# ReLU linear layer over input, its mean and conditioning, added to input

A Trainium2 kernel in Tile, and a series of changes to it. Each change is traced through the code, then its result is given.

The kernel computes `x + relu(x·Wx + mean·Wm + cond·Wc + b)` over eight groups of 512 rows, two groups per record. The vector engine turns 32×32 blocks of `x`, and `split_hi` and `split_lo` split them into two float32r parts that feed three matmul passes into six `ps_o` banks. The terms constant over a record are weighed on the scalar engine into a single-slot `terms` tile, summed by `add_up` and `add_partitions`, and made into a bias by `bias_term`. A static loop over steps `g * J + c` issues one product per step and interleaves splitting, bias work (through the `at` table), `relu`, turning back, the residual add and the store. `tc.manual_schedule()` keeps each engine's work in the code's order, and Tile's semaphores and slot releases order the engines against each other.

## The reference

~~~python
import numpy as np
import jax
import jax.numpy as jnp
def _softmax(x, axis=-1):
    return jax.nn.softmax(x, axis=axis)
def _gelu(x):
    return jax.nn.gelu(x, approximate=True)
def _silu(x):
    return jax.nn.silu(x)
def _sigmoid(x):
    return jax.nn.sigmoid(x)
def _layernorm(x, axis=-1, eps=1e-05):
    m = jnp.mean(x, axis=axis, keepdims=True)
    v = jnp.var(x, axis=axis, keepdims=True)
    return (x - m) / jnp.sqrt(v + eps)
def _scatter_add(tgt, idx, src, axis=0):
    return tgt.at[idx].add(src)
def _segment_sum(src, seg, n):
    return jax.ops.segment_sum(src, seg, n)
kernel_name = 'mk_cond_resid_d1_seqx_r2_4806c4'
def setup_inputs(seed: int=0):
    np.random.seed(seed)
    _w = jnp.asarray
    def _rec_inputs():
        import jax
        import jax.numpy as jnp
        _rk = jax.random.key(seed)
        x = 0.000341 + 1 * jax.random.normal(jax.random.fold_in(_rk, 1), (4, 1024, 512), jnp.float32)
        _lenS = 1024 - jax.random.randint(jax.random.fold_in(_rk, 7), (4,), 0, max(1, 1024 // 4) + 1, jnp.int32)
        _lenS2 = 1024 - jax.random.randint(jax.random.fold_in(_rk, 8), (4,), 0, max(1, 1024 // 4) + 1, jnp.int32)
        cond_512 = -0.003599 + 1.01223 * jax.random.normal(jax.random.fold_in(_rk, 11), (4, 256), jnp.float32)
        return (x, cond_512)
    x, cond_512 = _rec_inputs()
    def _L0_cond_setup():
        import jax, jax.numpy as jnp
        import numpy as np
        B, L, D = (8, 1024, 512)
        key = jax.random.key(seed)
        k0, k1, k2, k3 = jax.random.split(key, 4)
        hidden0 = jax.random.normal(k0, (B, D // 2), dtype=jnp.float32)
        hidden1 = jax.random.normal(k1, (B, D // 2), dtype=jnp.float32)
        x = jax.random.normal(k2, (B, L, D), dtype=jnp.float32)
        W = jax.random.normal(k3, (3 * D, D), dtype=jnp.float32) * (1.0 / np.sqrt(3 * D))
        b = jnp.zeros((D,), dtype=jnp.float32)
        return {'hidden0': hidden0, 'hidden1': hidden1, 'x': x, 'W': W, 'b': b}
    _L0_cond_all = _L0_cond_setup()
    _L0_cond_in = {k: v for k, v in _L0_cond_all.items() if k in ('W', 'b')}
    del _L0_cond_all
    return {'x': x, 'cond_512': cond_512, 'L0_cond_W': _L0_cond_in['W'], 'L0_cond_b': _L0_cond_in['b']}
def reference(x, cond_512, L0_cond_W, L0_cond_b):
    import jax
    import jax.numpy as jnp
    def _L0_cond_ref(hidden0, hidden1, x, W, b):
        import jax, jax.numpy as jnp
        import numpy as np
        B, L, D = (8, 1024, 512)
        hidden = jnp.concatenate([hidden0, hidden1], axis=-1)
        x_mean = jnp.mean(x, axis=1, keepdims=True)
        ones_L = jnp.ones((1, L, 1), dtype=x.dtype)
        fused = jnp.concatenate([x, x_mean * ones_L, hidden[:, None, :] * ones_L], axis=-1)
        relation = jax.nn.relu(jnp.einsum('bld,do->blo', fused, W) + b)
        return relation
    x = x + _L0_cond_ref(cond_512, cond_512, x, L0_cond_W, L0_cond_b)
    return x
_drawn_inputs = setup_inputs
def setup_inputs(seed=0):
    import zlib
    import numpy as np
    out = dict(_drawn_inputs(seed))
    spreads = {'L0_cond_b': (0.0, 0.1)}
    factors = {}
    for name, (base, spread) in spreads.items():
        noise = np.random.default_rng([zlib.crc32(name.encode()), seed]).standard_normal(out[name].shape)
        drawn = base * np.exp(spread * noise) if base else spread * noise
        out[name] = jnp.asarray(drawn.astype(out[name].dtype))
    for name, factor in factors.items():
        out[name] = (out[name] * factor).astype(out[name].dtype)
    return out
~~~

## The kernel

This version passes the check below.

~~~python
from contextlib import ExitStack
import concourse.bass as bass
import concourse.tile as tile
from concourse import mybir
from concourse.masks import make_identity
from concourse._compat import with_exitstack
F32 = mybir.dt.float32
F32R = mybir.dt.float32r
BF16 = mybir.dt.bfloat16
AF = mybir.ActivationFunctionType
ALU = mybir.AluOpType
AX = mybir.AxisListType
PSUM = bass.MemoryType.PSUM
N_WARM = 11
@with_exitstack
def kernel_body(
    ctx: ExitStack,
    tc: tile.TileContext,
    x: bass.AP,
    cond: bass.AP,
    W: bass.AP,
    b: bass.AP,
    out: bass.AP,
):
    nc = tc.nc
    B, L, D = x.shape
    H = cond.shape[1]
    P = 128
    Q = 32
    NQ = P // Q
    J = D // P
    KH = H // P
    T = 512
    NB = T // Q
    GR = L // T
    NG = B * GR
    HT = T // 2
    HB = NB // 2
    NZ = 6
    LEAD = 11
    const = ctx.enter_context(tc.tile_pool(name="const", bufs=1))
    wpool = ctx.enter_context(tc.tile_pool(name="wpool", bufs=1))
    zpool = ctx.enter_context(tc.tile_pool(name="zpool", bufs=NZ))
    spool = ctx.enter_context(tc.tile_pool(name="spool", bufs=J + LEAD + 2))
    small = ctx.enter_context(tc.tile_pool(name="small", bufs=2))
    rpool = ctx.enter_context(tc.tile_pool(name="rpool", bufs=4))
    opool = ctx.enter_context(tc.tile_pool(name="opool", bufs=3))
    ps_o = ctx.enter_context(tc.tile_pool(name="ps_o", bufs=6, space=PSUM))
    ps_x = ctx.enter_context(tc.tile_pool(name="ps_x", bufs=2, space=PSUM))
    ctx.enter_context(tc.manual_schedule())
    xv = x.rearrange("r (g n t) (i d) -> (r g) i t n d", t=Q, n=NB, i=NQ)
    ov = out.rearrange("r (g n t) (i d) -> (r g) i t n d", t=Q, n=NB, i=NQ)
    Wv = W.rearrange("(s i j a) o -> s i a j o", i=NQ, j=J, a=Q)
    def quarter(i):
        return slice(i * Q, (i + 1) * Q)
    ident = const.tile([P, P], F32, name="ident")
    make_identity(nc, ident)
    zs = {}
    def load_x(g, n0=0, n1=NB, engines=(nc.sync,) * 4):
        if g not in zs:
            zs[g] = zpool.tile([P, NB, P], F32, tag="z", name=f"z{g}")
        for i in range(NQ):
            engines[i].dma_start(out=zs[g][quarter(i), n0:n1], in_=xv[g, i, :, n0:n1])
    def load_w(w, s, j0=0, j1=J, engines=(nc.sync,) * 4):
        for i in range(NQ):
            engines[i].dma_start(out=w[quarter(i), j0:j1], in_=Wv[s, i, :, j0:j1])
    both = (nc.sync, nc.sync, nc.scalar, nc.scalar)
    w_x = wpool.tile([P, J, D], F32, tag="w", name="w_x")
    w_mean = const.tile([P, J, D], F32, name="w_mean")
    load_x(0, 0, HB, both)
    load_w(w_x, 0, 0, J // 2, both)
    load_w(w_x, 0, J // 2, J)
    c_sb = const.tile([B, H], F32, name="c_sb")
    nc.gpsimd.dma_start(out=c_sb, in_=cond)
    bT = const.tile([P, J], F32, name="bT")
    for i in range(NQ):
        nc.gpsimd.dma_start(
            out=bT[quarter(i)], in_=b.rearrange("(i j a) -> i a j", i=NQ, j=J)[i]
        )
    load_x(0, HB, NB)
    load_x(1)
    load_w(w_mean, 1)
    warm = const.tile([P, T], BF16, name="warm")
    nc.vector.memset(warm, 0.0)
    ones = const.tile([P, 1], F32, name="ones")
    nc.vector.memset(ones, 1.0)
    table_warm = const.tile([P, 1], F32, name="table_warm")
    nc.scalar.activation(table_warm, ones, AF.Relu)
    pw = ps_x.tile([P, T], F32, tag="aux", name="pw")
    pt = pw[:, : KH * B].rearrange("p (h b) -> p h b", h=KH)
    cT = const.tile([P, KH, B], F32, name="cT")
    def warm_up(n):
        for _ in range(n):
            nc.tensor.matmul(
                pw[:, KH * B :], lhsT=warm[:, :P], rhs=warm[:, KH * B :], start=True, stop=True
            )
    warm_up(N_WARM - 4)
    for h in range(KH):
        nc.tensor.matmul(
            pt[:, h, :], lhsT=c_sb[:, h * P : (h + 1) * P], rhs=ident[:B, :B],
            start=True, stop=True,
        )
    warm_up(4)
    quarters = const.tile([P, NQ, Q], F32, name="quarters")
    w_hi = const.tile([P, J, D], F32R, name="w_hi")
    w_lo = const.tile([P, J, D], F32R, name="w_lo")
    def given(t):
        return t.rearrange("p (i c a) -> p c i a", i=NQ, c=J)
    def reordered(t):
        return t.rearrange("p (c i a) -> p c i a", c=J, i=NQ)
    def split_w_hi(eng, j):
        out_, in_ = reordered(w_hi[:, j, :]), given(w_x[:, j, :])
        if eng is nc.scalar:
            eng.activation(out_, in_, AF.Copy)
        else:
            eng.tensor_copy(out_, in_)
    def split_w_lo(eng, j):
        eng.tensor_tensor(
            reordered(w_lo[:, j, :]),
            given(w_x[:, j, :]),
            reordered(w_hi[:, j, :].bitcast(F32)),
            ALU.subtract,
        )
    xT, hi, lo = {}, {}, {}
    NS = GR + 1
    sums = const.tile([P, B, J, NS], F32, name="sums")
    nc.gpsimd.memset(sums, 0.0)
    def prep_tiles(g):
        hi[g], lo[g] = [], []
    def turn(g, j, t0=0, t1=T):
        if not t0:
            if g > 1:
                xT[g, j] = ps_x.tile([P, T], F32, tag="aux", name=f"xT{g}_{j}")
            elif not j:
                first = opool.tile([P, J, T], F32, tag="o", name=f"xT{g}")
                for k in range(J):
                    xT[g, k] = first[:, k, :]
            hi[g].append(spool.tile([P, T], F32R, tag="hi", name=f"hi{g}_{j}"))
            lo[g].append(spool.tile([P, T], F32R, tag="lo", name=f"lo{g}_{j}"))
        nc.vector.transpose(
            xT[g, j][:, t0:t1].rearrange("p (n t) -> p n t", t=Q),
            zs[g][:, t0 // Q : t1 // Q, j * Q : (j + 1) * Q],
        )
    def split_hi(g, j, t0=0, t1=T):
        r, s = divmod(g, GR)
        if t0:
            s = NS - 1
        nc.scalar.activation(
            hi[g][j][:, t0:t1], xT[g, j][:, t0:t1], AF.Copy,
            accum_out=sums[:, r, j, s : s + 1],
        )
    def split_lo(g, j, t0=0, t1=T):
        nc.vector.tensor_tensor(
            lo[g][j][:, t0:t1], xT[g, j][:, t0:t1], hi[g][j][:, t0:t1].bitcast(F32),
            ALU.subtract,
        )
    wc = const.tile([P, KH * D], F32, name="wc")
    parts, totals = {}, {}
    def cond_weights(eng):
        eng.tensor_tensor(wc, w_cond[:, 0, :], w_cond[:, 1, :], ALU.add)
    def weigh_cond(r):
        terms = small.tile([P, J + KH, D], F32, tag="terms", bufs=1, name=f"terms{r}")
        parts[r] = terms
        for k in range(KH):
            nc.scalar.activation(
                terms[:, J + k, :], wc[:, k * D : (k + 1) * D], AF.Copy,
                scale=cT[:, k, r : r + 1],
            )
    def total(r):
        tot = small.tile([P, J], F32, tag="tot", name=f"tot{r}")
        nc.vector.tensor_reduce(tot, sums[:, r], AX.X, ALU.add)
        nc.vector.tensor_scalar(tot, tot, 1.0 / L, None, ALU.mult)
        totals[r] = tot
    def weigh_mean(r, j0=0, j1=J):
        for j in range(j0, j1):
            nc.scalar.activation(
                parts[r][:, j, :], w_mean[:, j, :], AF.Copy, scale=totals[r][:, j : j + 1]
            )
    def add_up(r, eng):
        t = parts[r]
        eng.tensor_tensor(t[:, 0:2, :], t[:, 0:2, :], t[:, 2:4, :], ALU.add)
        eng.tensor_tensor(t[:, 0, :], t[:, 0, :], t[:, 1, :], ALU.add)
        for k in range(KH):
            eng.tensor_tensor(t[:, 0, :], t[:, 0, :], t[:, J + k, :], ALU.add)
    def add_partitions(r):
        terms = parts[r]
        turned = terms[:, 1, :]
        nc.vector.transpose(turned, terms[:, 0, :])
        s = small.tile([P, D // Q], F32, tag="s", name=f"s{r}")
        nc.vector.tensor_reduce(s, turned.rearrange("p (k a) -> p k a", a=Q), AX.X, ALU.add)
        parts[r] = s
    biases = {}
    def bias_term(r):
        pb = ps_x.tile([P, NQ, J], F32, tag="aux", name=f"pb{r}")
        nc.tensor.matmul(
            pb.rearrange("p i c -> p (i c)"), lhsT=quarters.rearrange("p i a -> p (i a)"),
            rhs=parts.pop(r), start=True, stop=True,
        )
        t = small.tile([P, J], F32, tag="bias", name=f"bias{r}")
        for i in range(NQ):
            q = quarter(i)
            nc.vector.tensor_tensor(t[q], pb[q, i, :], bT[q], ALU.add)
        biases[r] = t
    def bank(g, c):
        return ps_o.tile([P, T], F32, tag="po", name=f"po{g}_{c}")
    def passes(g):
        return ((w_hi, hi[g]), (w_lo, hi[g]), (w_hi, lo[g]))
    def product(po, g, c, t0=0, t1=T):
        n = 0
        for w, v in passes(g):
            for j in range(J):
                nc.tensor.matmul(
                    po[:, t0:t1], lhsT=w[:, j, c * P : (c + 1) * P], rhs=v[j][:, t0:t1],
                    start=(n == 0), stop=(n == 3 * J - 1),
                )
                n += 1
    def product_in_order(pos, order, t0, t1):
        for n, (w, v, j) in enumerate(order):
            for c in range(J):
                nc.tensor.matmul(
                    pos[c][:, t0:t1], lhsT=w[:, j, c * P : (c + 1) * P], rhs=v[j][:, t0:t1],
                    start=(n == 0), stop=(n == len(order) - 1),
                )
    outs, ys = {}, {}
    def relu(g, c, po, t0=0, t1=T):
        y = rpool.tile([P, T], F32, tag="y", name=f"y{g}_{c}_{t0}")
        nc.scalar.activation(
            y[:, t0:t1], po[:, t0:t1], AF.Relu, bias=biases[g // GR][:, c : c + 1]
        )
        ys[g, c, t0] = y
    def turn_back(g, c, t0=0, t1=T):
        if g not in outs:
            outs[g] = opool.tile([P, NB, P], F32, tag="o", name=f"o{g}")
        nc.vector.transpose(
            outs[g][:, t0 // Q : t1 // Q, c * Q : (c + 1) * Q],
            ys.pop((g, c, t0))[:, t0:t1].rearrange("p (n t) -> p n t", t=Q),
        )
    def add_x(eng, g, n0, n1, c=None):
        d = slice(0, P) if c is None else slice(c * Q, (c + 1) * Q)
        o = outs[g][:, n0:n1, d]
        eng.tensor_tensor(o, o, zs[g][:, n0:n1, d], ALU.add)
    def store(g, n0=0, n1=NB, engines=(nc.sync,) * 4):
        for i in range(NQ):
            engines[i].dma_start(out=ov[g, i, :, n0:n1], in_=outs[g][quarter(i), n0:n1])
    prep_tiles(0)
    prep_tiles(1)
    for j in range(J):
        turn(0, j, 0, HT)
        split_hi(0, j, 0, HT)
    split_w_hi(nc.vector, 0)
    split_w_hi(nc.scalar, 1)
    split_lo(0, 0, 0, HT)
    split_lo(0, 1, 0, HT)
    split_w_hi(nc.vector, 3)
    split_w_hi(nc.scalar, 2)
    split_lo(0, 2, 0, HT)
    split_lo(0, 3, 0, HT)
    for j in range(J):
        split_w_lo(nc.vector if j < J // 2 else nc.gpsimd, j)
    w_cond = wpool.tile([P, 2, KH * D], F32, tag="w", name="w_cond")
    nc.sync.dma_start(
        out=w_cond.rearrange("p s (h o) -> p s h o", h=KH),
        in_=W[2 * D : 3 * D].rearrange("(s h p) o -> p s h o", p=P, h=KH),
    )
    for g in range(2, NZ):
        load_x(g)
    for j in range(J):
        turn(0, j, HT, T)
        split_hi(0, j, HT, T)
    for j in range(J):
        split_lo(0, j, HT, T)
    nc.vector.tensor_copy(cT, pt)
    pos = [bank(0, c) for c in range(J)]
    product_in_order(
        pos,
        [(w_hi, hi[0], 0), (w_hi, hi[0], 1), (w_hi, lo[0], 0), (w_hi, lo[0], 1)]
        + [(w_hi, hi[0], 3), (w_hi, hi[0], 2), (w_hi, lo[0], 3), (w_hi, lo[0], 2)]
        + [(w_lo, hi[0], j) for j in range(J)],
        0, HT,
    )
    for j in range(J):
        turn(1, j)
        split_hi(1, j)
    split_lo(1, 0)
    total(0)
    for j in range(1, J):
        split_lo(1, j)
    delta = small.tile([P, Q], F32, tag="delta", bufs=1, name="delta")
    nc.vector.tensor_reduce(
        delta, ident.rearrange("p (i a) -> p a i", i=NQ), AX.X, ALU.add
    )
    nc.vector.tensor_copy(quarters, delta.unsqueeze(1).to_broadcast([P, NQ, Q]))
    product_in_order(pos, [(w, v, j) for w, v in passes(0) for j in range(J)], HT, T)
    cond_weights(nc.vector)
    kept = opool.tile([P, J, T], F32, tag="o", name="kept")
    for c in range(J):
        nc.scalar.activation(kept[:, c, :], pos[c], AF.Copy)
    weigh_cond(0)
    weigh_mean(0)
    add_up(0, nc.gpsimd)
    waiting = [(0, c, kept[:, c, :]) for c in range(J)]
    ready, turned = [], []
    todo = [(g, j) for g in range(2, NG) for j in range(J)]
    at = {2 * J - 2: [lambda: add_partitions(0)], 2 * J - 1: [lambda: bias_term(0)]}
    def split_turned(step):
        while turned:
            g, j = turned.pop(0)
            split_lo(g, j)
            if g % GR == GR - 1:
                r = g // GR
                if j == J - 1:
                    weigh_cond(r)
                    total(r)
                    weigh_mean(r, 0, J // 2)
                    at[step + 1] = [
                        lambda: weigh_mean(r, J // 2, J), lambda: add_up(r, nc.gpsimd)
                    ]
                    at[step + 4] = [lambda: add_partitions(r), lambda: bias_term(r)]
    def turn_back_ready():
        while ready:
            g, c = ready.pop(0)
            turn_back(g, c)
            if c == J - 1:
                add_x(nc.gpsimd if g % GR else nc.vector, g, 0, HB)
                add_x(nc.gpsimd, g, HB, NB)
                store(g)
                if g + NZ < NG:
                    load_x(g + NZ)
    for g in range(1, NG - 1):
        for c in range(J):
            step = g * J + c
            po = bank(g, c)
            product(po, g, c)
            fresh = []
            while waiting and waiting[0][0] // GR in biases and len(fresh) < 2:
                g1, c1, po1 = waiting.pop(0)
                relu(g1, c1, po1)
                fresh.append((g1, c1))
            new = 0
            while todo and new < 2 and todo[0][0] * J + todo[0][1] <= step + LEAD:
                g1, c1 = todo.pop(0)
                if c1 == 0:
                    prep_tiles(g1)
                turn(g1, c1)
                split_hi(g1, c1)
                split_turned(step)
                turned.append((g1, c1))
                new += 1
            if not new:
                split_turned(step)
            if step in at:
                split_turned(step)
            for f in at.pop(step, []):
                f()
            turn_back_ready()
            ready += fresh
            waiting.append((g, c, po))
    g = NG - 1
    for t0 in (0, HT):
        n0, n1 = t0 // Q, (t0 + HT) // Q
        for c in range(J):
            po = bank(g, c)
            product(po, g, c, t0, t0 + HT)
            turn_back_ready()
            for f in at.pop(g * J + c, []) if not t0 else []:
                f()
            while waiting:
                g1, c1, po1 = waiting.pop(0)
                relu(g1, c1, po1)
                turn_back_ready()
                ready.append((g1, c1))
            turn_back_ready()
            relu(g, c, po, t0, t0 + HT)
            turn_back(g, c, t0, t0 + HT)
            add_x(nc.vector if t0 and c == J - 1 else nc.gpsimd, g, n0, n1, c)
        store(g, n0, n1, (nc.sync, nc.sync, nc.sync, nc.gpsimd) if t0 else (nc.sync,) * 4)
_INS = ["x", "cond_512", "L0_cond_W", "L0_cond_b"]
_OUTS = [((4, 1024, 512), "float32")]
def kernel(**inputs):
    import numpy as _np
    import concourse.bacc as _bacc
    import concourse.tile as _tile
    from concourse import mybir as _mybir
    from concourse.bass_utils import run_bass_kernel_spmd as _run
    nc = _bacc.Bacc("TRN2", target_bir_lowering=False, num_devices=1)
    arrays, args = {}, []
    for name in _INS:
        a = _np.ascontiguousarray(inputs[name])
        arrays[f"in_{name}_dram"] = a
        args.append(nc.dram_tensor(f"in_{name}_dram", a.shape, _mybir.dt.from_np(a.dtype), kind="ExternalInput").ap())
    for i, (shape, dtype) in enumerate(_OUTS):
        dt = _mybir.dt.from_np(_np.dtype(dtype))
        args.append(nc.dram_tensor(f"out_{i}_dram", shape, dt, kind="ExternalOutput").ap())
    with _tile.TileContext(nc) as tc:
        kernel_body(tc, *args)
    r = _run(nc, [arrays], core_ids=[0])
    return r.results[0]["out_0_dram"]
~~~

## The check

Each version is built for the chip and then run in the instruction-level simulator with its race detector on. The run must end, and the outputs must be finite and agree with the reference within bounds. A version can fail by a data race (a PSUM bank conflict among them), a semaphore race, a deadlock, NaN or inf, wrong values, a read of memory that it has not written, or a refusal by the build. The simulator fills memory that was never written with NaN and refuses most reads of bytes that still belong to an earlier tile. Tile gives a tile its slot at its first write; tiles of one tag take their slots in the order in which the code first writes them, while other ready work may be reordered; a deadlock over slots is found when the kernel is built.

## Change 1, to the kernel above

~~~diff
--- before.py
+++ after.py
@@ -65,7 +65,7 @@
         for i in range(NQ):
             engines[i].dma_start(out=w[quarter(i), j0:j1], in_=Wv[s, i, :, j0:j1])
     both = (nc.sync, nc.sync, nc.scalar, nc.scalar)
-    w_x = wpool.tile([P, J, D], F32, tag="w", name="w_x")
+    w_x = const.tile([P, J, D], F32, name="w_x")
     w_mean = const.tile([P, J, D], F32, name="w_mean")
     load_x(0, 0, HB, both)
     load_w(w_x, 0, 0, J // 2, both)
@@ -80,6 +80,13 @@
     load_x(0, HB, NB)
     load_x(1)
     load_w(w_mean, 1)
+    w_cond = const.tile([P, 2, KH * D], F32, name="w_cond")
+    nc.sync.dma_start(
+        out=w_cond.rearrange("p s (h o) -> p s h o", h=KH),
+        in_=W[2 * D : 3 * D].rearrange("(s h p) o -> p s h o", p=P, h=KH),
+    )
+    for g in range(2, NZ):
+        load_x(g)
     warm = const.tile([P, T], BF16, name="warm")
     nc.vector.memset(warm, 0.0)
     ones = const.tile([P, 1], F32, name="ones")
~~~

The change moves `w_x` to `const`, adds an early `w_cond` there with its load and early `load_x` calls, and leaves the later `w_cond` tile and loads in place. Two things are to be checked: whether the second loads into `zs[2]` to `zs[5]` are ordered before every read of them, and whether all pools together still fit in an SBUF partition.

For groups 2 to 5 the first `load_x(g)` creates `zs[g]`; the second finds `g` already in `zs` and issues four more DMAs into the same tile. Tile's access history holds both sets of writes, so the second set follows the first. The first reader, `turn(2, 0)`, is issued in the loop after both, and so are all `add_x` calls on these tiles. The reads are ordered.

Per partition, `const` held `w_mean`, `w_hi` and `w_lo` at 8 KiB each, `wc` 4, `c_sb` and `warm` 1 each, `ident` and `quarters` 0.5 each: 31 KiB. `w_x` and the new `w_cond` raise it to 47. `wpool` still carries the later `w_cond`, 8 KiB. `zpool` takes 6 × 8 = 48, `spool` 17 × (2 + 2) = 68, `terms` 12, `rpool` 4 × 2 = 8. That is 191 KiB before `opool`, which asks for 3 × 8 = 24.

The Trainium skill's page "SBUF — State Buffer" leaves about 208 KiB usable. The pools need 215, so `opool` cannot be placed.

Verdict: the build refuses it.

Result: the version was refused by the build.

~~~text
ValueError: Not enough space for pool "opool" with 24 kb per partition, max_allocated=0 in MemoryType.SB. There was 16.15625 kb per partition left
  Pool allocated at kernel.py:47
  line 402, in kernel: kernel_body(tc, *args)
~~~

## Change 2, to the kernel above

~~~diff
--- before.py
+++ after.py
@@ -65,7 +65,7 @@
         for i in range(NQ):
             engines[i].dma_start(out=w[quarter(i), j0:j1], in_=Wv[s, i, :, j0:j1])
     both = (nc.sync, nc.sync, nc.scalar, nc.scalar)
-    w_x = wpool.tile([P, J, D], F32, tag="w", name="w_x")
+    w_x = const.tile([P, J, D], F32, name="w_x")
     w_mean = const.tile([P, J, D], F32, name="w_mean")
     load_x(0, 0, HB, both)
     load_w(w_x, 0, 0, J // 2, both)
@@ -80,6 +80,13 @@
     load_x(0, HB, NB)
     load_x(1)
     load_w(w_mean, 1)
+    w_cond = const.tile([P, 2, KH * D], F32, name="w_cond")
+    nc.sync.dma_start(
+        out=w_cond.rearrange("p s (h o) -> p s h o", h=KH),
+        in_=W[2 * D : 3 * D].rearrange("(s h p) o -> p s h o", p=P, h=KH),
+    )
+    for g in range(2, NZ):
+        load_x(g)
     warm = const.tile([P, T], BF16, name="warm")
     nc.vector.memset(warm, 0.0)
     ones = const.tile([P, 1], F32, name="ones")
@@ -159,8 +166,7 @@
     def cond_weights(eng):
         eng.tensor_tensor(wc, w_cond[:, 0, :], w_cond[:, 1, :], ALU.add)
     def weigh_cond(r):
-        terms = small.tile([P, J + KH, D], F32, tag="terms", bufs=1, name=f"terms{r}")
-        parts[r] = terms
+        terms = parts[r]
         for k in range(KH):
             nc.scalar.activation(
                 terms[:, J + k, :], wc[:, k * D : (k + 1) * D], AF.Copy,
@@ -171,8 +177,9 @@
         nc.vector.tensor_reduce(tot, sums[:, r], AX.X, ALU.add)
         nc.vector.tensor_scalar(tot, tot, 1.0 / L, None, ALU.mult)
         totals[r] = tot
-    def weigh_mean(r, j0=0, j1=J):
-        for j in range(j0, j1):
+    def weigh_mean(r):
+        parts[r] = small.tile([P, J + KH, D], F32, tag="terms", bufs=1, name=f"terms{r}")
+        for j in range(J):
             nc.scalar.activation(
                 parts[r][:, j, :], w_mean[:, j, :], AF.Copy, scale=totals[r][:, j : j + 1]
             )
@@ -222,6 +229,10 @@
                     start=(n == 0), stop=(n == len(order) - 1),
                 )
     outs, ys = {}, {}
+    def keep(g, c, po):
+        y = rpool.tile([P, T], F32, tag="kept", name=f"kept{g}_{c}")
+        nc.scalar.activation(y, po, AF.Copy)
+        return y
     def relu(g, c, po, t0=0, t1=T):
         y = rpool.tile([P, T], F32, tag="y", name=f"y{g}_{c}_{t0}")
         nc.scalar.activation(
@@ -257,13 +268,6 @@
     split_lo(0, 3, 0, HT)
     for j in range(J):
         split_w_lo(nc.vector if j < J // 2 else nc.gpsimd, j)
-    w_cond = wpool.tile([P, 2, KH * D], F32, tag="w", name="w_cond")
-    nc.sync.dma_start(
-        out=w_cond.rearrange("p s (h o) -> p s h o", h=KH),
-        in_=W[2 * D : 3 * D].rearrange("(s h p) o -> p s h o", p=P, h=KH),
-    )
-    for g in range(2, NZ):
-        load_x(g)
     for j in range(J):
         turn(0, j, HT, T)
         split_hi(0, j, HT, T)
@@ -292,16 +296,15 @@
     nc.vector.tensor_copy(quarters, delta.unsqueeze(1).to_broadcast([P, NQ, Q]))
     product_in_order(pos, [(w, v, j) for w, v in passes(0) for j in range(J)], HT, T)
     cond_weights(nc.vector)
-    kept = opool.tile([P, J, T], F32, tag="o", name="kept")
-    for c in range(J):
-        nc.scalar.activation(kept[:, c, :], pos[c], AF.Copy)
+    weigh_mean(0)
+    kept = [keep(0, c, pos[c]) for c in range(J)]
     weigh_cond(0)
-    weigh_mean(0)
     add_up(0, nc.gpsimd)
-    waiting = [(0, c, kept[:, c, :]) for c in range(J)]
+    waiting = [(0, c, kept[c]) for c in range(J)]
+    in_sbuf = {(0, c) for c in range(J)}
     ready, turned = [], []
     todo = [(g, j) for g in range(2, NG) for j in range(J)]
-    at = {2 * J - 2: [lambda: add_partitions(0)], 2 * J - 1: [lambda: bias_term(0)]}
+    at = {2 * J - 1: [lambda: add_partitions(0), lambda: bias_term(0)]}
     def split_turned(step):
         while turned:
             g, j = turned.pop(0)
@@ -309,19 +312,17 @@
             if g % GR == GR - 1:
                 r = g // GR
                 if j == J - 1:
+                    total(r)
+                    weigh_mean(r)
                     weigh_cond(r)
-                    total(r)
-                    weigh_mean(r, 0, J // 2)
-                    at[step + 1] = [
-                        lambda: weigh_mean(r, J // 2, J), lambda: add_up(r, nc.gpsimd)
-                    ]
-                    at[step + 4] = [lambda: add_partitions(r), lambda: bias_term(r)]
+                    add_up(r, nc.gpsimd)
+                    at[step + 5] = [lambda: add_partitions(r), lambda: bias_term(r)]
     def turn_back_ready():
         while ready:
             g, c = ready.pop(0)
             turn_back(g, c)
             if c == J - 1:
-                add_x(nc.gpsimd if g % GR else nc.vector, g, 0, HB)
+                add_x(nc.gpsimd, g, 0, HB)
                 add_x(nc.gpsimd, g, HB, NB)
                 store(g)
                 if g + NZ < NG:
@@ -354,6 +355,11 @@
                 f()
             turn_back_ready()
             ready += fresh
+            held = [n for n, (g1, c1, po1) in enumerate(waiting) if not (g1, c1) in in_sbuf]
+            if len(held) > 4:
+                g1, c1, po1 = waiting[held[0]]
+                waiting[held[0]] = (g1, c1, keep(g1, c1, po1))
+                in_sbuf.add((g1, c1))
             waiting.append((g, c, po))
     g = NG - 1
     for t0 in (0, HT):
~~~

The change moves `w_x` and `w_cond` to `const` with earlier loads, lets `weigh_mean` create `terms`, and copies waiting banks to SBUF through a new `kept` tag in `rpool`. Two things are to be checked: whether the pools, with `spool` and `opool` at their old depths, fit in an SBUF partition, and whether `parts[r]` exists before every `weigh_cond(r)`.

Per partition, `const` held 31 KiB of large tiles: `w_mean`, `w_hi`, `w_lo` at 8 each, `wc` 4, `c_sb` and `warm` 1 each, `ident` and `quarters` 0.5 each. `w_x` and `w_cond` now add 16, giving 47. `wpool` is left without a tile. `zpool` takes 6 × 8 = 48. `spool` keeps `bufs=J + LEAD + 2`, 17 slots of a 2 KiB `hi` and a 2 KiB `lo`, so 68. `terms` takes 12. `rpool` has two tags of four 2 KiB tiles, `y` and `kept`, so 16.

These come to 191 KiB. `opool` keeps `bufs=3` and asks for 3 × 8 = 24 more. The total of 215 KiB exceeds the roughly 208 KiB usable on trn2, so at most about 17 KiB remain where 24 are asked, and the pool cannot be placed.

`weigh_mean(r)` sets `parts[r]`, and both before the loop and in `split_turned` it is called before `weigh_cond(r)`. That order holds; the build ends on space.

Verdict: the build refuses it.

Result: the version was refused by the build.

~~~text
ValueError: Not enough space for pool "opool" with 24 kb per partition, max_allocated=0 in MemoryType.SB. There was 16.15625 kb per partition left
  Pool allocated at kernel.py:47
  line 401, in kernel: kernel_body(tc, *args)
~~~

## Change 3, to the kernel above

~~~diff
--- before.py
+++ after.py
@@ -39,12 +39,11 @@
     NZ = 6
     LEAD = 11
     const = ctx.enter_context(tc.tile_pool(name="const", bufs=1))
-    wpool = ctx.enter_context(tc.tile_pool(name="wpool", bufs=1))
     zpool = ctx.enter_context(tc.tile_pool(name="zpool", bufs=NZ))
-    spool = ctx.enter_context(tc.tile_pool(name="spool", bufs=J + LEAD + 2))
+    spool = ctx.enter_context(tc.tile_pool(name="spool", bufs=J + LEAD))
     small = ctx.enter_context(tc.tile_pool(name="small", bufs=2))
     rpool = ctx.enter_context(tc.tile_pool(name="rpool", bufs=4))
-    opool = ctx.enter_context(tc.tile_pool(name="opool", bufs=3))
+    opool = ctx.enter_context(tc.tile_pool(name="opool", bufs=2))
     ps_o = ctx.enter_context(tc.tile_pool(name="ps_o", bufs=6, space=PSUM))
     ps_x = ctx.enter_context(tc.tile_pool(name="ps_x", bufs=2, space=PSUM))
     ctx.enter_context(tc.manual_schedule())
@@ -65,7 +64,7 @@
         for i in range(NQ):
             engines[i].dma_start(out=w[quarter(i), j0:j1], in_=Wv[s, i, :, j0:j1])
     both = (nc.sync, nc.sync, nc.scalar, nc.scalar)
-    w_x = wpool.tile([P, J, D], F32, tag="w", name="w_x")
+    w_x = const.tile([P, J, D], F32, name="w_x")
     w_mean = const.tile([P, J, D], F32, name="w_mean")
     load_x(0, 0, HB, both)
     load_w(w_x, 0, 0, J // 2, both)
@@ -80,6 +79,13 @@
     load_x(0, HB, NB)
     load_x(1)
     load_w(w_mean, 1)
+    w_cond = const.tile([P, 2, KH * D], F32, name="w_cond")
+    nc.sync.dma_start(
+        out=w_cond.rearrange("p s (h o) -> p s h o", h=KH),
+        in_=W[2 * D : 3 * D].rearrange("(s h p) o -> p s h o", p=P, h=KH),
+    )
+    for g in range(2, NZ):
+        load_x(g)
     warm = const.tile([P, T], BF16, name="warm")
     nc.vector.memset(warm, 0.0)
     ones = const.tile([P, 1], F32, name="ones")
@@ -159,8 +165,7 @@
     def cond_weights(eng):
         eng.tensor_tensor(wc, w_cond[:, 0, :], w_cond[:, 1, :], ALU.add)
     def weigh_cond(r):
-        terms = small.tile([P, J + KH, D], F32, tag="terms", bufs=1, name=f"terms{r}")
-        parts[r] = terms
+        terms = parts[r]
         for k in range(KH):
             nc.scalar.activation(
                 terms[:, J + k, :], wc[:, k * D : (k + 1) * D], AF.Copy,
@@ -171,8 +176,9 @@
         nc.vector.tensor_reduce(tot, sums[:, r], AX.X, ALU.add)
         nc.vector.tensor_scalar(tot, tot, 1.0 / L, None, ALU.mult)
         totals[r] = tot
-    def weigh_mean(r, j0=0, j1=J):
-        for j in range(j0, j1):
+    def weigh_mean(r):
+        parts[r] = small.tile([P, J + KH, D], F32, tag="terms", bufs=1, name=f"terms{r}")
+        for j in range(J):
             nc.scalar.activation(
                 parts[r][:, j, :], w_mean[:, j, :], AF.Copy, scale=totals[r][:, j : j + 1]
             )
@@ -222,6 +228,10 @@
                     start=(n == 0), stop=(n == len(order) - 1),
                 )
     outs, ys = {}, {}
+    def keep(g, c, po):
+        y = rpool.tile([P, T], F32, tag="kept", name=f"kept{g}_{c}")
+        nc.scalar.activation(y, po, AF.Copy)
+        return y
     def relu(g, c, po, t0=0, t1=T):
         y = rpool.tile([P, T], F32, tag="y", name=f"y{g}_{c}_{t0}")
         nc.scalar.activation(
@@ -257,13 +267,6 @@
     split_lo(0, 3, 0, HT)
     for j in range(J):
         split_w_lo(nc.vector if j < J // 2 else nc.gpsimd, j)
-    w_cond = wpool.tile([P, 2, KH * D], F32, tag="w", name="w_cond")
-    nc.sync.dma_start(
-        out=w_cond.rearrange("p s (h o) -> p s h o", h=KH),
-        in_=W[2 * D : 3 * D].rearrange("(s h p) o -> p s h o", p=P, h=KH),
-    )
-    for g in range(2, NZ):
-        load_x(g)
     for j in range(J):
         turn(0, j, HT, T)
         split_hi(0, j, HT, T)
@@ -292,16 +295,15 @@
     nc.vector.tensor_copy(quarters, delta.unsqueeze(1).to_broadcast([P, NQ, Q]))
     product_in_order(pos, [(w, v, j) for w, v in passes(0) for j in range(J)], HT, T)
     cond_weights(nc.vector)
-    kept = opool.tile([P, J, T], F32, tag="o", name="kept")
-    for c in range(J):
-        nc.scalar.activation(kept[:, c, :], pos[c], AF.Copy)
+    weigh_mean(0)
+    kept = [keep(0, c, pos[c]) for c in range(J)]
     weigh_cond(0)
-    weigh_mean(0)
     add_up(0, nc.gpsimd)
-    waiting = [(0, c, kept[:, c, :]) for c in range(J)]
+    waiting = [(0, c, kept[c]) for c in range(J)]
+    in_sbuf = {(0, c) for c in range(J)}
     ready, turned = [], []
     todo = [(g, j) for g in range(2, NG) for j in range(J)]
-    at = {2 * J - 2: [lambda: add_partitions(0)], 2 * J - 1: [lambda: bias_term(0)]}
+    at = {2 * J - 1: [lambda: add_partitions(0), lambda: bias_term(0)]}
     def split_turned(step):
         while turned:
             g, j = turned.pop(0)
@@ -309,19 +311,17 @@
             if g % GR == GR - 1:
                 r = g // GR
                 if j == J - 1:
+                    total(r)
+                    weigh_mean(r)
                     weigh_cond(r)
-                    total(r)
-                    weigh_mean(r, 0, J // 2)
-                    at[step + 1] = [
-                        lambda: weigh_mean(r, J // 2, J), lambda: add_up(r, nc.gpsimd)
-                    ]
-                    at[step + 4] = [lambda: add_partitions(r), lambda: bias_term(r)]
+                    add_up(r, nc.gpsimd)
+                    at[step + 5] = [lambda: add_partitions(r), lambda: bias_term(r)]
     def turn_back_ready():
         while ready:
             g, c = ready.pop(0)
             turn_back(g, c)
             if c == J - 1:
-                add_x(nc.gpsimd if g % GR else nc.vector, g, 0, HB)
+                add_x(nc.gpsimd, g, 0, HB)
                 add_x(nc.gpsimd, g, HB, NB)
                 store(g)
                 if g + NZ < NG:
@@ -354,6 +354,11 @@
                 f()
             turn_back_ready()
             ready += fresh
+            held = [n for n, (g1, c1, po1) in enumerate(waiting) if not (g1, c1) in in_sbuf]
+            if len(held) > 4:
+                g1, c1, po1 = waiting[held[0]]
+                waiting[held[0]] = (g1, c1, keep(g1, c1, po1))
+                in_sbuf.add((g1, c1))
             waiting.append((g, c, po))
     g = NG - 1
     for t0 in (0, HT):
~~~

The change moves `w_x` and `w_cond` to `const` with earlier loads, shrinks `spool` and `opool`, reorders the bias work, and copies waiting banks into a `kept` tag. Two things are to be checked: whether `spool` at `J + LEAD` and `opool` at two slots free a slot for every first write, and whether `terms` of one record is released by `add_partitions` without waiting on the next record's `weigh_mean`.

Number the `hi` and `lo` tiles k = 4g + j. Tile k reuses the slot of tile k − 15, and the loop writes it no earlier than step k − 11. For j below 3, tile k − 15 belongs to group g − 4, last read at step 4g − 13, before step 4g − 11. For j = 3 it belongs to group g − 3, last read at step 4g − 9, before step 4g − 8. In tag `o`, the two `xT` tiles finish before the loop, and `outs[g]` needs only `store(g - 2)`, issued earlier. The pools sum to about 200 KiB, under 208.

`weigh_mean(1)` is issued at step 7 and `weigh_mean(2)` at step 12, each shortly before `add_partitions(0)` or `add_partitions(1)` in the same step. Ahead of `add_partitions(0)` on the vector engine stand `split_lo(3, 3)` and `total(1)`; they need `split_hi(3, 3)`, which precedes `weigh_mean(1)` on the scalar engine. Column (5,3) stands the same way to `weigh_mean(2)`. `weigh_mean(3)` at step 21 follows `add_partitions(2)` at step 17. `weigh_cond` writes into the same `parts[r]`.

Verdict: it passes the check.

Result: the version passed the check.

## Change 4, to the kernel above

~~~diff
--- before.py
+++ after.py
@@ -80,6 +80,13 @@
     load_x(0, HB, NB)
     load_x(1)
     load_w(w_mean, 1)
+    w_cond = const.tile([P, 2, KH * D], F32, name="w_cond")
+    nc.sync.dma_start(
+        out=w_cond.rearrange("p s (h o) -> p s h o", h=KH),
+        in_=W[2 * D : 3 * D].rearrange("(s h p) o -> p s h o", p=P, h=KH),
+    )
+    for g in range(2, NZ):
+        load_x(g)
     warm = const.tile([P, T], BF16, name="warm")
     nc.vector.memset(warm, 0.0)
     ones = const.tile([P, 1], F32, name="ones")
~~~

The change adds a `w_cond` tile in `const` with its load and early `load_x` calls for groups 2 to 5, while the later `wpool` tile and the later loads remain. Two things are to be checked: whether the extra tile leaves the pools within an SBUF partition, and whether the repeated loads into `zs[g]` finish before `turn` and `add_x` read those tiles.

Per partition, `const` holds `w_mean`, `w_hi`, `w_lo` at 8 KiB each, `wc` 4, `c_sb` and `warm` 1 each, `ident` and `quarters` 0.5 each, 31 in all; the added `w_cond` makes 39. `wpool` stays at 8, because `w_x` and the later `w_cond` share tag `w`. `zpool` is 48, `spool` 17 × 4 = 68, `terms` 12, `rpool` 8, `opool` 24. The sum is 207 KiB. The remaining tiles (`bT`, `ones`, `table_warm`, `cT`, `sums`, `tot`, `s`, `bias`, `delta`) stay under 1 KiB even when padded to 32 bytes, so the pools fit in 208 KiB.

The early `load_x(g)` calls create `zs[2]` to `zs[5]`, which with `z0` and `z1` fill six of six `zpool` slots. The later calls find `zs[g]` and write the same tile with the same rows; Tile orders a write after a write. `turn` and `add_x` on these groups are issued after both and wait for them. `cond_weights` reads the name `w_cond` when called, which is the loaded `wpool` tile.

Verdict: it passes the check.

Result: the version passed the check.

## Change 5, on top of change 3

~~~diff
--- before.py
+++ after.py
@@ -127,11 +127,14 @@
             reordered(w_hi[:, j, :].bitcast(F32)),
             ALU.subtract,
         )
-    xT, hi, lo = {}, {}, {}
+    xT, hi, lo, sums = {}, {}, {}, {}
     NS = GR + 1
-    sums = const.tile([P, B, J, NS], F32, name="sums")
-    nc.gpsimd.memset(sums, 0.0)
     def prep_tiles(g):
+        r, s = divmod(g, GR)
+        if s == 0:
+            sums[r] = small.tile([P, J, NS], F32, tag="sums", name=f"sums{r}")
+            if r:
+                nc.gpsimd.memset(sums[r], 0.0)
         hi[g], lo[g] = [], []
     def turn(g, j, t0=0, t1=T):
         if not t0:
@@ -153,7 +156,7 @@
             s = NS - 1
         nc.scalar.activation(
             hi[g][j][:, t0:t1], xT[g, j][:, t0:t1], AF.Copy,
-            accum_out=sums[:, r, j, s : s + 1],
+            accum_out=sums[r][:, j, s : s + 1],
         )
     def split_lo(g, j, t0=0, t1=T):
         nc.vector.tensor_tensor(
@@ -165,19 +168,19 @@
     def cond_weights(eng):
         eng.tensor_tensor(wc, w_cond[:, 0, :], w_cond[:, 1, :], ALU.add)
     def weigh_cond(r):
-        terms = parts[r]
+        terms = small.tile([P, J + KH, D], F32, tag="terms", bufs=1, name=f"terms{r}")
         for k in range(KH):
             nc.scalar.activation(
                 terms[:, J + k, :], wc[:, k * D : (k + 1) * D], AF.Copy,
                 scale=cT[:, k, r : r + 1],
             )
+        parts[r] = terms
     def total(r):
         tot = small.tile([P, J], F32, tag="tot", name=f"tot{r}")
-        nc.vector.tensor_reduce(tot, sums[:, r], AX.X, ALU.add)
+        nc.vector.tensor_reduce(tot, sums[r], AX.X, ALU.add)
         nc.vector.tensor_scalar(tot, tot, 1.0 / L, None, ALU.mult)
         totals[r] = tot
     def weigh_mean(r):
-        parts[r] = small.tile([P, J + KH, D], F32, tag="terms", bufs=1, name=f"terms{r}")
         for j in range(J):
             nc.scalar.activation(
                 parts[r][:, j, :], w_mean[:, j, :], AF.Copy, scale=totals[r][:, j : j + 1]
@@ -294,16 +297,17 @@
     )
     nc.vector.tensor_copy(quarters, delta.unsqueeze(1).to_broadcast([P, NQ, Q]))
     product_in_order(pos, [(w, v, j) for w, v in passes(0) for j in range(J)], HT, T)
-    cond_weights(nc.vector)
-    weigh_mean(0)
     kept = [keep(0, c, pos[c]) for c in range(J)]
-    weigh_cond(0)
-    add_up(0, nc.gpsimd)
     waiting = [(0, c, kept[c]) for c in range(J)]
     in_sbuf = {(0, c) for c in range(J)}
     ready, turned = [], []
     todo = [(g, j) for g in range(2, NG) for j in range(J)]
-    at = {2 * J - 1: [lambda: add_partitions(0), lambda: bias_term(0)]}
+    at = {
+        J: [lambda: cond_weights(nc.gpsimd)],
+        J + 1: [lambda: weigh_cond(0), lambda: weigh_mean(0)],
+        J + 2: [lambda: add_up(0, nc.vector), lambda: add_partitions(0)],
+        J + 3: [lambda: bias_term(0)],
+    }
     def split_turned(step):
         while turned:
             g, j = turned.pop(0)
@@ -312,10 +316,13 @@
                 r = g // GR
                 if j == J - 1:
                     total(r)
-                    weigh_mean(r)
-                    weigh_cond(r)
-                    add_up(r, nc.gpsimd)
-                    at[step + 5] = [lambda: add_partitions(r), lambda: bias_term(r)]
+                    eng, n = (nc.vector, 0) if r == 1 else (nc.gpsimd, 3)
+                    at.setdefault(step + 1, []).extend(
+                        [lambda: weigh_cond(r), lambda: weigh_mean(r)]
+                    )
+                    at.setdefault(step + 2, []).append(lambda: add_up(r, eng))
+                    at.setdefault(step + 2 + n, []).append(lambda: add_partitions(r))
+                    at.setdefault(step + 3 + n, []).append(lambda: bias_term(r))
     def turn_back_ready():
         while ready:
             g, c = ready.pop(0)
~~~

The change makes `sums` a per-record tile, zeroed only for `r > 0`, lets `weigh_cond` create `terms`, and spreads the bias work over steps through `at`. Two things are to be checked: whether `split_hi` writes every column of `sums[0]` before `total(0)` reads it, and whether each `weigh_cond(r)` can take the single `terms` slot after `add_partitions(r - 1)` and before `weigh_mean(r)`.

`sums[0]` is [P, J, NS], four columns of three entries, without a memset. `split_hi(0, j, 0, HT)` writes entry 0, `split_hi(0, j, HT, T)` sets `s = NS - 1` and writes entry 2, and `split_hi(1, j)` writes entry 1. With j from 0 to 3 that is 12 of 12, all issued before `total(0)`, whose reduce Tile orders after them. Later records write entries 0 and 1, and the memset supplies entry 2. Two `sums` slots suffice: `sums[2]` is first written at step 8, after `total(0)`, and `sums[3]` at step 13, after `total(1)` at step 7.

`weigh_cond(0)` to `weigh_cond(3)` run at steps 5, 8, 14 and 22, each followed in its list by `weigh_mean` of that record. `add_partitions(0)` to `add_partitions(2)` run at steps 6, 9 and 18. Each release is therefore queued before the next first write of `terms`.

`bias_term(3)` at step 27 leaves four columns for the tail, where every `relu` of theirs is followed by `turn_back_ready` and every `relu` of group 7 by its own `turn_back`, so four `y` slots are enough.

Verdict: it passes the check.

Result: the version passed the check.

## Change 6, on top of change 5

~~~diff
--- before.py
+++ after.py
@@ -167,13 +167,14 @@
     parts, totals = {}, {}
     def cond_weights(eng):
         eng.tensor_tensor(wc, w_cond[:, 0, :], w_cond[:, 1, :], ALU.add)
-    def weigh_cond(r):
+    def weigh_cond(r, eng):
         terms = small.tile([P, J + KH, D], F32, tag="terms", bufs=1, name=f"terms{r}")
         for k in range(KH):
             nc.scalar.activation(
                 terms[:, J + k, :], wc[:, k * D : (k + 1) * D], AF.Copy,
                 scale=cT[:, k, r : r + 1],
             )
+        eng.tensor_tensor(terms[:, J, :], terms[:, J, :], terms[:, J + 1, :], ALU.add)
         parts[r] = terms
     def total(r):
         tot = small.tile([P, J], F32, tag="tot", name=f"tot{r}")
@@ -189,8 +190,7 @@
         t = parts[r]
         eng.tensor_tensor(t[:, 0:2, :], t[:, 0:2, :], t[:, 2:4, :], ALU.add)
         eng.tensor_tensor(t[:, 0, :], t[:, 0, :], t[:, 1, :], ALU.add)
-        for k in range(KH):
-            eng.tensor_tensor(t[:, 0, :], t[:, 0, :], t[:, J + k, :], ALU.add)
+        eng.tensor_tensor(t[:, 0, :], t[:, 0, :], t[:, J, :], ALU.add)
     def add_partitions(r):
         terms = parts[r]
         turned = terms[:, 1, :]
@@ -304,7 +304,7 @@
     todo = [(g, j) for g in range(2, NG) for j in range(J)]
     at = {
         J: [lambda: cond_weights(nc.gpsimd)],
-        J + 1: [lambda: weigh_cond(0), lambda: weigh_mean(0)],
+        J + 1: [lambda: weigh_cond(0, nc.vector), lambda: weigh_mean(0)],
         J + 2: [lambda: add_up(0, nc.vector), lambda: add_partitions(0)],
         J + 3: [lambda: bias_term(0)],
     }
@@ -314,15 +314,15 @@
             split_lo(g, j)
             if g % GR == GR - 1:
                 r = g // GR
-                if j == J - 1:
+                if j == 0:
+                    weigh_cond(r, nc.vector if r == 1 else nc.gpsimd)
+                elif j == J - 1:
                     total(r)
+                    at.setdefault(step + 1, []).append(lambda r=r: weigh_mean(r))
                     eng, n = (nc.vector, 0) if r == 1 else (nc.gpsimd, 3)
-                    at.setdefault(step + 1, []).extend(
-                        [lambda: weigh_cond(r), lambda: weigh_mean(r)]
-                    )
-                    at.setdefault(step + 2, []).append(lambda: add_up(r, eng))
-                    at.setdefault(step + 2 + n, []).append(lambda: add_partitions(r))
-                    at.setdefault(step + 3 + n, []).append(lambda: bias_term(r))
+                    at.setdefault(step + 2, []).append(lambda r=r, eng=eng: add_up(r, eng))
+                    at.setdefault(step + 2 + n, []).append(lambda r=r: add_partitions(r))
+                    at.setdefault(step + 3 + n, []).append(lambda r=r: bias_term(r))
     def turn_back_ready():
         while ready:
             g, c = ready.pop(0)
@@ -355,8 +355,6 @@
                 new += 1
             if not new:
                 split_turned(step)
-            if step in at:
-                split_turned(step)
             for f in at.pop(step, []):
                 f()
             turn_back_ready()
@@ -379,9 +377,7 @@
             while waiting:
                 g1, c1, po1 = waiting.pop(0)
                 relu(g1, c1, po1)
-                turn_back_ready()
                 ready.append((g1, c1))
-            turn_back_ready()
             relu(g, c, po, t0, t0 + HT)
             turn_back(g, c, t0, t0 + HT)
             add_x(nc.vector if t0 and c == J - 1 else nc.gpsimd, g, n0, n1, c)
~~~

The change adds the two conditioning terms inside `weigh_cond`, issues it at column 0 of a record's last group, and drops the extra `split_turned` call and two tail `turn_back_ready` calls. Two things are to be checked: whether `weigh_cond(r)` and its add can get the `terms` slot without blocking `add_partitions(r - 1)`, and whether four `y` slots cover the tail's `relu` calls.

`at` still holds `add_up(0, nc.vector)` and `add_partitions(0)` under key 6, run after the step's turns. In step 6, turning (3,1) makes `split_turned` split (3,0). With `if j == 0:` that issues `weigh_cond(1, nc.vector)`: two scalar activations that first write record 1's `terms`, then a vector `tensor_tensor` that reads them. Only afterwards does key 6 put `add_partitions(0)` on the vector queue.

`terms` has one slot, and record 0 holds it until `add_partitions(0)` has read it. The activations of `weigh_cond(1)` wait for that slot. The vector add waits for the activations. `add_up(0, nc.vector)` and `add_partitions(0)` are behind that add on a strict FIFO queue. The slot is never released, and the circle is closed at step 6.

The `y` slots hide a second fault. `bias_term(3)` falls at the end of step 27, so four `relu` calls of group 6 fill all four slots, and `turn_back` of (7,0) is queued ahead of theirs. That lies in the tail, which the blocked queues of step 6 never reach.

Verdict: it deadlocks.

Result: the version deadlocked.

~~~text
DeadlockException: Deadlock detected!
Tile terms1_431 (needed by I-432, InstActivation from kernel.py::173) is waiting for a slot of tag 'terms' of pool 'small' (bufs=1); all of that tag's slots are held by terms0_398.
If the tiles on a line above must be live at the same time, raise bufs= for their tag or give some of them another tag.
  line 402, in kernel: with _tile.TileContext(nc) as tc:
~~~

## Change 7, on top of change 5

~~~diff
--- before.py
+++ after.py
@@ -167,13 +167,14 @@
     parts, totals = {}, {}
     def cond_weights(eng):
         eng.tensor_tensor(wc, w_cond[:, 0, :], w_cond[:, 1, :], ALU.add)
-    def weigh_cond(r):
+    def weigh_cond(r, eng):
         terms = small.tile([P, J + KH, D], F32, tag="terms", bufs=1, name=f"terms{r}")
         for k in range(KH):
             nc.scalar.activation(
                 terms[:, J + k, :], wc[:, k * D : (k + 1) * D], AF.Copy,
                 scale=cT[:, k, r : r + 1],
             )
+        eng.tensor_tensor(terms[:, J, :], terms[:, J, :], terms[:, J + 1, :], ALU.add)
         parts[r] = terms
     def total(r):
         tot = small.tile([P, J], F32, tag="tot", name=f"tot{r}")
@@ -189,8 +190,7 @@
         t = parts[r]
         eng.tensor_tensor(t[:, 0:2, :], t[:, 0:2, :], t[:, 2:4, :], ALU.add)
         eng.tensor_tensor(t[:, 0, :], t[:, 0, :], t[:, 1, :], ALU.add)
-        for k in range(KH):
-            eng.tensor_tensor(t[:, 0, :], t[:, 0, :], t[:, J + k, :], ALU.add)
+        eng.tensor_tensor(t[:, 0, :], t[:, 0, :], t[:, J, :], ALU.add)
     def add_partitions(r):
         terms = parts[r]
         turned = terms[:, 1, :]
@@ -297,32 +297,32 @@
     )
     nc.vector.tensor_copy(quarters, delta.unsqueeze(1).to_broadcast([P, NQ, Q]))
     product_in_order(pos, [(w, v, j) for w, v in passes(0) for j in range(J)], HT, T)
+    cond_weights(nc.vector)
     kept = [keep(0, c, pos[c]) for c in range(J)]
+    weigh_cond(0, nc.vector)
+    weigh_mean(0)
+    add_up(0, nc.vector)
+    add_partitions(0)
     waiting = [(0, c, kept[c]) for c in range(J)]
     in_sbuf = {(0, c) for c in range(J)}
     ready, turned = [], []
     todo = [(g, j) for g in range(2, NG) for j in range(J)]
-    at = {
-        J: [lambda: cond_weights(nc.gpsimd)],
-        J + 1: [lambda: weigh_cond(0), lambda: weigh_mean(0)],
-        J + 2: [lambda: add_up(0, nc.vector), lambda: add_partitions(0)],
-        J + 3: [lambda: bias_term(0)],
-    }
+    at = {}
     def split_turned(step):
         while turned:
             g, j = turned.pop(0)
             split_lo(g, j)
             if g % GR == GR - 1:
                 r = g // GR
-                if j == J - 1:
+                if j == 0:
+                    weigh_cond(r, nc.vector if r == 1 else nc.gpsimd)
+                elif j == J - 1:
                     total(r)
+                    at.setdefault(step + 1, []).append(lambda r=r: weigh_mean(r))
                     eng, n = (nc.vector, 0) if r == 1 else (nc.gpsimd, 3)
-                    at.setdefault(step + 1, []).extend(
-                        [lambda: weigh_cond(r), lambda: weigh_mean(r)]
-                    )
-                    at.setdefault(step + 2, []).append(lambda: add_up(r, eng))
-                    at.setdefault(step + 2 + n, []).append(lambda: add_partitions(r))
-                    at.setdefault(step + 3 + n, []).append(lambda: bias_term(r))
+                    at.setdefault(step + 2, []).append(lambda r=r, eng=eng: add_up(r, eng))
+                    at.setdefault(step + 2 + n, []).append(lambda r=r: add_partitions(r))
+                    at.setdefault(step + 3 + n, []).append(lambda r=r: bias_term(r))
     def turn_back_ready():
         while ready:
             g, c = ready.pop(0)
@@ -338,6 +338,10 @@
             step = g * J + c
             po = bank(g, c)
             product(po, g, c)
+            if step == 2 * J - 1:
+                bias_term(0)
+            for f in at.pop(step, []):
+                f()
             fresh = []
             while waiting and waiting[0][0] // GR in biases and len(fresh) < 2:
                 g1, c1, po1 = waiting.pop(0)
@@ -355,10 +359,6 @@
                 new += 1
             if not new:
                 split_turned(step)
-            if step in at:
-                split_turned(step)
-            for f in at.pop(step, []):
-                f()
             turn_back_ready()
             ready += fresh
             held = [n for n, (g1, c1, po1) in enumerate(waiting) if not (g1, c1) in in_sbuf]
@@ -379,9 +379,7 @@
             while waiting:
                 g1, c1, po1 = waiting.pop(0)
                 relu(g1, c1, po1)
-                turn_back_ready()
                 ready.append((g1, c1))
-            turn_back_ready()
             relu(g, c, po, t0, t0 + HT)
             turn_back(g, c, t0, t0 + HT)
             add_x(nc.vector if t0 and c == J - 1 else nc.gpsimd, g, n0, n1, c)
~~~

The change prepares record 0's bias terms before the loop, adds the conditioning terms inside an earlier `weigh_cond`, runs `at` entries right after `product`, and drops some `split_turned` and `turn_back_ready` calls. Two things are to be checked: whether every `add_partitions(r - 1)` is issued before `weigh_cond(r)` claims the `terms` slot, and whether the tail's `relu` calls fit in four `y` slots.

`weigh_cond(0, nc.vector)` through `add_partitions(0)` are issued before the loop; `weigh_cond(1)` follows when (3,0) is split at step 6. Column (3,3) is split at step 8, so `add_partitions(1)` is under key 10. Step 10 runs its `at` entries right after `product`, then splits (5,0) and issues `weigh_cond(2)`. `total(2)` at step 13 puts `add_partitions(2)` under key 18, which runs before (7,0) is split in step 18 and issues `weigh_cond(3)`. Every last reader of `terms` is queued before the next first write. `terms[:, J, :]` holds both conditioning terms after the new add, so one add in `add_up` takes them all.

`bias_term(3)` runs at step 27 ahead of that step's `relu` calls, so (6,0) and (6,1) are done there and two columns remain. The tail's first `turn_back_ready` queues `turn_back` for those two. `y` of (6,2) and (6,3) fill the four slots, and `relu` of (7,0) takes one that an already queued `turn_back` frees. At c = 1, (6,2) and (6,3) are turned back before the next `relu`.

Verdict: it passes the check.

Result: the version passed the check.

## Change 8, on top of change 5

~~~diff
--- before.py
+++ after.py
@@ -355,8 +355,6 @@
                 new += 1
             if not new:
                 split_turned(step)
-            if step in at:
-                split_turned(step)
             for f in at.pop(step, []):
                 f()
             turn_back_ready()
@@ -379,9 +377,7 @@
             while waiting:
                 g1, c1, po1 = waiting.pop(0)
                 relu(g1, c1, po1)
-                turn_back_ready()
                 ready.append((g1, c1))
-            turn_back_ready()
             relu(g, c, po, t0, t0 + HT)
             turn_back(g, c, t0, t0 + HT)
             add_x(nc.vector if t0 and c == J - 1 else nc.gpsimd, g, n0, n1, c)
~~~

The change removes the `split_turned` call made when `step in at`, and two `turn_back_ready` calls in the loop over the last group. Two things are to be checked: whether each `at` entry of a record still runs after `total(r)` and before its bias is needed, and whether the `y` tiles outstanding in the tail never need more than the four slots of `rpool`.

For records 1 to 3, the keys of `at` are set by the same `split_turned` call that issues `total(r)`. Column (3,3) now stays in `turned` until step 8, so record 1 gets keys 9, 10 and 11, and `bias_term(1)` precedes the first `relu` of group 2 at step 12. Record 2 has `total` at step 13 and keys 14 to 19. Record 3 has `total` at step 21 and `bias_term(3)` under key 27. That order holds.

Key 27 runs after the `relu` test of step 27, so (6,0) to (6,3) all enter the tail in `waiting`, with `ready` empty. At c = 0 four `relu` calls fill the four `y` slots and only append to `ready`. `relu` of (7,0) asks for a fifth slot. `turn_back(g, c, t0, t0 + HT)` for (7,0) is queued on the vector engine next, and `turn_back` of (6,0) to (6,3) only at c = 1, behind it.

So (7,0)'s `relu` waits for a `turn_back` of group 6, which is behind (7,0)'s `turn_back`, which waits for that `relu`. Products then fill six `ps_o` banks and stop too.

Verdict: it deadlocks.

Result: the version deadlocked.

~~~text
DeadlockException: Deadlock detected!
Tile y7_0_0_1049 (needed by I-1050, InstActivation from kernel.py::240) is waiting for a slot of tag 'y' of pool 'rpool' (bufs=4); all of that tag's slots are held by y6_0_0_1041, y6_1_0_1043, y6_2_0_1045, y6_3_0_1047.
Tile po7_2_1154 (needed by I-1155, InstMatmult from kernel.py::221) is waiting for a slot of tag 'po' of pool 'ps_o' (bufs=6); all of that tag's slots are held by po7_0_1028, po7_0_1120, po7_1_1054, po7_1_1137, po7_2_1082, po7_3_1099.
If the tiles on a line above must be live at the same time, raise bufs= for their tag or give some of them another tag.
  line 402, in kernel: with _tile.TileContext(nc) as tc:
~~~

## Change 9, on top of change 3

~~~diff
--- before.py
+++ after.py
@@ -321,7 +321,7 @@
             g, c = ready.pop(0)
             turn_back(g, c)
             if c == J - 1:
-                add_x(nc.gpsimd, g, 0, HB)
+                add_x(nc.gpsimd if g % GR else nc.vector, g, 0, HB)
                 add_x(nc.gpsimd, g, HB, NB)
                 store(g)
                 if g + NZ < NG:
@@ -354,11 +354,6 @@
                 f()
             turn_back_ready()
             ready += fresh
-            held = [n for n, (g1, c1, po1) in enumerate(waiting) if not (g1, c1) in in_sbuf]
-            if len(held) > 4:
-                g1, c1, po1 = waiting[held[0]]
-                waiting[held[0]] = (g1, c1, keep(g1, c1, po1))
-                in_sbuf.add((g1, c1))
             waiting.append((g, c, po))
     g = NG - 1
     for t0 in (0, HT):
~~~

The change removes the code that copies waiting PSUM banks to SBUF inside the loop, and runs the first half of `add_x` on the vector engine for even groups. Two things are to be checked: whether six `ps_o` banks hold all products that wait for `bias_term`, and whether the two `add_x` halves on different engines touch disjoint parts of `outs[g]` before `store`.

`bias_term(0)` runs at step 7 and `bias_term(1)` at step 12. Group 0 waits in `kept`, outside PSUM. Banks go to (1,0) at step 4 through (2,1) at step 9, six in all. Step 10 asks for a seventh, and `relu` of (1,0), issued in step 10 under `biases[0]`, frees one; it does not depend on that step's product. Step 11 issues `relu` for (1,2) and (1,3), which serve steps 12 and 13. At step 13 the banks hold (2,0) to (2,3), (3,0) and (3,1), and `relu` of (2,0), now with `biases[1]`, supplies step 14. `bias_term(2)` at step 17 and `bias_term(3)` at step 26 find two and three banks of their record in use. Six suffice.

For even g, `add_x` on `nc.vector` covers n from 0 to `HB`, 0 to 7, and on `nc.gpsimd` from 8 to 15. The ranges are disjoint, both follow the last `turn_back` of the group, and both only read `zs[g]`. `store(g)` reads all of `outs[g]`, so Tile makes it wait for both engines.

Verdict: it passes the check.

Result: the version passed the check.

## Change 10, on top of change 5

~~~diff
--- before.py
+++ after.py
@@ -328,7 +328,7 @@
             g, c = ready.pop(0)
             turn_back(g, c)
             if c == J - 1:
-                add_x(nc.gpsimd, g, 0, HB)
+                add_x(nc.gpsimd if g % GR else nc.vector, g, 0, HB)
                 add_x(nc.gpsimd, g, HB, NB)
                 store(g)
                 if g + NZ < NG:
@@ -361,11 +361,6 @@
                 f()
             turn_back_ready()
             ready += fresh
-            held = [n for n, (g1, c1, po1) in enumerate(waiting) if not (g1, c1) in in_sbuf]
-            if len(held) > 4:
-                g1, c1, po1 = waiting[held[0]]
-                waiting[held[0]] = (g1, c1, keep(g1, c1, po1))
-                in_sbuf.add((g1, c1))
             waiting.append((g, c, po))
     g = NG - 1
     for t0 in (0, HT):
~~~

The change removes the in-loop copying of waiting PSUM banks to SBUF, and gives the first half of `add_x` to the vector engine for even groups. Two things are to be checked: whether every `bank` request can be met from six `ps_o` slots given when each `bias_term(r)` runs, and whether both `add_x` halves complete on `outs[g]` before `store(g)` reads it.

`bias_term` of records 0 to 3 runs at steps 7, 10, 19 and 27. Group 0 is in `kept`, so PSUM holds (1,0) to (2,1), six of six, after step 9. The request of step 10 takes the bank that `relu` of (1,0) frees in step 10; that `relu` needs `biases[0]` and nothing from step 10's product. (1,1) serves step 11, (1,2) and (1,3) serve steps 12 and 13, and `relu` of (2,0) follows at step 12 under `biases[1]`. Group 4 holds four banks when `bias_term(2)` runs. Group 6 holds four when `bias_term(3)` runs, the tail's first `bank` is a fifth, and the `relu` calls at c = 0 free the four.

For even groups `add_x` on `nc.vector` writes n from 0 to 7 of `outs[g]`, and on `nc.gpsimd` n from 8 to 15. Both are issued after the last `turn_back` and before `store(g)`. The store's DMAs read every n, so Tile makes them wait for both writers. The tail still calls `turn_back_ready` after each `relu` of group 6, which keeps the four `y` slots moving.

Verdict: it passes the check.

Result: the version passed the check.

## Change 11, on top of change 5

~~~diff
--- before.py
+++ after.py
@@ -189,8 +189,7 @@
         t = parts[r]
         eng.tensor_tensor(t[:, 0:2, :], t[:, 0:2, :], t[:, 2:4, :], ALU.add)
         eng.tensor_tensor(t[:, 0, :], t[:, 0, :], t[:, 1, :], ALU.add)
-        for k in range(KH):
-            eng.tensor_tensor(t[:, 0, :], t[:, 0, :], t[:, J + k, :], ALU.add)
+        eng.tensor_tensor(t[:, 0, :], t[:, 0, :], t[:, J, :], ALU.add)
     def add_partitions(r):
         terms = parts[r]
         turned = terms[:, 1, :]
~~~

The change replaces the loop in `add_up` that adds `t[:, J + k, :]` for each `k` with one add of `t[:, J, :]`. Two things are to be checked: whether `t[:, J, :]` holds the whole conditioning contribution when `add_up` reads it, and whether `add_partitions(r)` still reads `terms[:, 0, :]` only after the last add into it.

In the version it starts from, `weigh_cond` writes two slices: for k = 0 and 1, `terms[:, J + k, :]` receives `wc[:, k * D : (k + 1) * D]` scaled by `cT[:, k, r : r + 1]`. Each k covers 128 of the 256 conditioning inputs, so `terms[:, 4, :]` holds inputs 0 to 127 and `terms[:, 5, :]` inputs 128 to 255. No line adds slice 5 into slice 4. The new `add_up` reads slices 0 to 3 and then `t[:, J, :]`, which is slice 4 alone. Slice 5 is written and never read, so half of the conditioning product is missing from the sum.

`add_partitions(r)` transposes `terms[:, 0, :]`. The last add into that slice precedes it, on the same vector queue for records 0 and 1 and on the gpsimd engine for records 2 and 3, and Tile orders the read after the write in both cases. The order holds, so an incomplete sum is passed on faithfully.

`bias_term` turns it into the bias of every row of the record, and the output before and after `relu` is wrong in all four records.

Verdict: it gives wrong values.

Result: the version gave wrong values.

~~~text
output 0 (4, 1024, 512): relative error 2.403e-01 (under 2e-2 is asked for); farthest at (2, 572, 283): 1.4263397455215454 for 2.846463203430176
~~~

## Change 12, on top of change 3

~~~diff
--- before.py
+++ after.py
@@ -165,7 +165,8 @@
     def cond_weights(eng):
         eng.tensor_tensor(wc, w_cond[:, 0, :], w_cond[:, 1, :], ALU.add)
     def weigh_cond(r):
-        terms = parts[r]
+        terms = small.tile([P, J + KH, D], F32, tag="terms", bufs=1, name=f"terms{r}")
+        parts[r] = terms
         for k in range(KH):
             nc.scalar.activation(
                 terms[:, J + k, :], wc[:, k * D : (k + 1) * D], AF.Copy,
~~~

The change makes `weigh_cond` create its own `terms` tile and store it in `parts[r]`, while `weigh_mean` still creates one as well. Two things are to be checked: whether the tile that `add_up` reads holds both the mean terms and the conditioning terms, and whether the `terms` tag with `bufs=1` can serve every first write that `weigh_mean` and `weigh_cond` make.

Before the loop `weigh_mean(0)` creates a `terms` tile, stores it in `parts[0]` and writes slices 0 to 3. `weigh_cond(0)` then creates another tile of the same tag, puts it in `parts[0]` and writes slices 4 and 5 only. `add_up(0, nc.gpsimd)` takes `t = parts[r]`, the second tile, and its first add reads `t[:, 0:2, :]` and `t[:, 2:4, :]`. No instruction has written those slices of that tile. The mean terms went into the first tile.

The tag has `bufs=1`, so both tiles lie at one address. The first tile's only accesses are the four activations of `weigh_mean(0)`; after them its slot is released and the second tile takes it, so slots do not block. Slices 0 to 3 of that slot still hold bytes of the first tile, and the simulator refuses most reads of bytes that belong to an earlier tile, this add's among them.

The slot holds the mean terms there, yet no instruction writes them into the second tile. The refusal comes at record 0's first add.

Verdict: it reads memory that it has not written, or goes out of bounds.

Result: the version read memory that it had not written, or went out of bounds.

~~~text
RuntimeError: Attempt to read data for sbuf tensor terms0_353 (id: 52) accessed memory that's potentially conflicting with
  - terms0_340 (line 181, id: 47)
~~~
